# A change to a kernel

A Trainium2 kernel in Tile for eight cores. Each change is traced through the code before it is run; then its result is given, and at the end why.

## The inputs

From the reference program:

~~~python
kernel_name = 'mk_seq_postln_d1_jaxref_r8_97cdf3'
_drawn_inputs = setup_float32
def setup_float32(seed: int=0):
    np.random.seed(seed)
    _w = jnp.asarray
    def _L0_attn_setup():
        import jax, jax.numpy as jnp
        import numpy as np
        D = 128
        B, L = (4, 1024)
        EPS = 1e-06
        key = jax.random.key(0)
        ks = jax.random.split(key, 5)
        scale = 0.02
        X = jax.random.normal(ks[0], (B, L, D), dtype=jnp.float32)
        Wq = jax.random.normal(ks[1], (D, D), dtype=jnp.float32) * scale
        Wk = jax.random.normal(ks[2], (D, D), dtype=jnp.float32) * scale
        Wv = jax.random.normal(ks[3], (D, D), dtype=jnp.float32) * scale
        Wc = jax.random.normal(ks[4], (D, D), dtype=jnp.float32) * scale
        return {'X': X, 'Wq': Wq, 'Wk': Wk, 'Wv': Wv, 'Wc': Wc}
    _L0_attn_in = _L0_attn_setup()
    def _L0_ffn_setup():
        import jax, jax.numpy as jnp
        import numpy as np
        B, S, D, F, E, TOP_K = (4, 256, 128, 512, 8, 2)
        LN_EPS = 1e-05
        key = jax.random.key(0)
        ks = jax.random.split(key, 4)
        sc = lambda fan_in: 1.0 / np.sqrt(fan_in)
        return {'x': jax.random.normal(ks[0], (B, S, D), jnp.float32), 'W1': jax.random.normal(ks[1], (E, D, F), jnp.float32) * sc(D), 'b1': jnp.zeros((E, F), jnp.float32), 'W2': jax.random.normal(ks[2], (E, F, D), jnp.float32) * sc(F), 'b2': jnp.zeros((E, D), jnp.float32), 'Wr': jax.random.normal(ks[3], (D, E), jnp.float32) * sc(D), 'br': jnp.zeros((E,), jnp.float32), 'gamma': jnp.ones((D,), jnp.float32), 'beta': jnp.zeros((D,), jnp.float32)}
    _L0_ffn_in = _L0_ffn_setup()
    _d = {'L0_attn_X': _L0_attn_in['X'], 'L0_attn_Wq': _L0_attn_in['Wq'], 'L0_attn_Wk': _L0_attn_in['Wk'], 'L0_attn_Wv': _L0_attn_in['Wv'], 'L0_attn_Wc': _L0_attn_in['Wc'], 'L0_ffn_W1': _L0_ffn_in['W1'], 'L0_ffn_b1': _L0_ffn_in['b1'], 'L0_ffn_W2': _L0_ffn_in['W2'], 'L0_ffn_b2': _L0_ffn_in['b2'], 'L0_ffn_Wr': _L0_ffn_in['Wr'], 'L0_ffn_br': _L0_ffn_in['br'], 'L0_ffn_gamma': _L0_ffn_in['gamma'], 'L0_ffn_beta': _L0_ffn_in['beta']}
    _x0 = _d['L0_attn_X']
    _d['L0_attn_X'] = jax.random.normal(jax.random.fold_in(jax.random.key(0), 1), (8, 256, 128), dtype=_x0.dtype)
    del _x0
    return _d
def setup_float32(seed=0):
    import zlib
    import numpy as np
    out = dict(_drawn_inputs(seed))
    spreads = {'L0_ffn_b1': (0.0, 0.341),
     'L0_ffn_b2': (0.0, 0.278),
     'L0_ffn_br': (0.0, 0.1),
     'L0_ffn_gamma': (1.0, 0.2),
     'L0_ffn_beta': (0.0, 0.1)}
    factors = {'L0_attn_Wq': 8.0, 'L0_attn_Wk': 8.0, 'L0_attn_Wv': 8.0, 'L0_attn_Wc': 8.0}
    for name, (base, spread) in spreads.items():
        noise = np.random.default_rng([zlib.crc32(name.encode()), seed]).standard_normal(out[name].shape)
        drawn = base * np.exp(spread * noise) if base else spread * noise
        out[name] = jnp.asarray(drawn.astype(out[name].dtype))
    for name, factor in factors.items():
        out[name] = (out[name] * factor).astype(out[name].dtype)
    return out
def setup_inputs():
    return {k: jnp.asarray(v).astype(jnp.bfloat16) for k, v in setup_float32(0).items()}
~~~

## The kernel

This version passes the check below.

~~~python
from concourse import bass, mybir
from concourse.libnrt import (
    PhysicalAddress,
    get_dma_mask_from_physical,
    logical_to_physical_core_id,
)
AF = mybir.ActivationFunctionType
OP = mybir.AluOpType
F32 = mybir.dt.float32
BF = mybir.dt.bfloat16
U32 = mybir.dt.uint32
ET = mybir.EngineType
def input_shard_spec():
    return {"L0_attn_X": (("core_a", "core_b", "hbm"), None, None)}
def kernel(tc, ins, outs):
    nc = tc.nc
    out = outs[0]
    X = ins["L0_attn_X"]
    P = 128
    with (
        tc.sbuf_pool(name="sb", bufs=1) as sb,
        tc.psum_pool(name="ps", bufs=1) as ps,
    ):
        def T(shape, dt, name):
            return sb.tile(shape, dt, name=name, tag=name)
        def PT(shape, dt, name, tag):
            return ps.tile(shape, dt, name=name, tag=tag)
        every = T([P, 8, 256], BF, "every")
        mine = T([P, 2, P], BF, "mine")
        x = T([P, 2, P], BF, "x")
        wkv = T([P, 2, P], BF, "wkv")
        wq = T([P, P], BF, "wq")
        wc = T([P, P], BF, "wc")
        nc.sync.dma_start(out=x[:], in_=X[0].rearrange("(p j) d -> p j d", j=2))
        nc.scalar.dma_start(out=wkv[:, 0], in_=ins["L0_attn_Wk"][:, :])
        nc.sync.dma_start(out=wkv[:, 1], in_=ins["L0_attn_Wv"][:, :])
        nc.scalar.dma_start(out=wq[:], in_=ins["L0_attn_Wq"][:, :])
        nc.sync.dma_start(out=wc[:], in_=ins["L0_attn_Wc"][:, :])
        ident = T([P, P], BF, "ident")
        nc.gpsimd.memset(ident[:], 0.0)
        nc.gpsimd.affine_select(out=ident[:], in_=ident[:], pattern=[[-1, P]],
                                compare_op=OP.not_equal, fill=1.0, base=0, channel_multiplier=1)
        ones = T([P, P], BF, "ones")
        nc.gpsimd.memset(ones[:], 1.0)
        ui = T([P, P], BF, "ui")
        nc.gpsimd.affine_select(out=ui[:], in_=ones[:], pattern=[[1, P]],
                                compare_op=OP.is_ge, fill=0.0, base=0, channel_multiplier=-1)
        us = T([P, P], BF, "us")
        nc.gpsimd.affine_select(out=us[:], in_=ones[:], pattern=[[1, P]],
                                compare_op=OP.is_gt, fill=0.0, base=0, channel_multiplier=-1)
        inv = T([P, 1], BF, "inv")
        nc.gpsimd.memset(inv[:], 1.0 / 256)
        epsln = T([P, 1], F32, "epsln")
        nc.gpsimd.memset(epsln[:], 1e-5)
        expb = T([P, 1], F32, "expb")
        nc.gpsimd.memset(expb[:], -27.725887222397812)
        onesr = T([1, P], F32, "onesr")
        nc.gpsimd.memset(onesr[:], 1.0)
        wr = T([P, 8], BF, "wr")
        nc.gpsimd.dma_start(out=wr[:], in_=ins["L0_ffn_Wr"][:, :])
        br = T([1, 8], BF, "br")
        nc.gpsimd.dma_start(out=br[:], in_=ins["L0_ffn_br"][:].unsqueeze(0))
        b1r = T([32, P], BF, "b1r")
        nc.gpsimd.dma_start(out=b1r[:], in_=ins["L0_ffn_b1"].rearrange("e (b f) -> (e b) f", f=P))
        b2 = T([1, 8, P], BF, "b2")
        nc.gpsimd.dma_start(out=b2[:], in_=ins["L0_ffn_b2"][:, :].unsqueeze(0))
        gam = T([P, P], BF, "gam")
        nc.gpsimd.dma_start(out=gam[:], in_=ins["L0_ffn_gamma"][:].unsqueeze(0).to_broadcast([P, P]))
        bet = T([P, P], BF, "bet")
        nc.gpsimd.dma_start(out=bet[:], in_=ins["L0_ffn_beta"][:].unsqueeze(0).to_broadcast([P, P]))
        w1 = T([P, 8 * 512], BF, "w1")
        nc.sync.dma_start(out=w1[:].rearrange("d (e f) -> d e f", e=8),
                          in_=ins["L0_ffn_W1"].rearrange("e d f -> d e f"))
        w2 = T([P, 8 * 512], BF, "w2")
        nc.sync.dma_start(out=w2[:].rearrange("f (e b d) -> f e b d", e=8, b=4),
                          in_=ins["L0_ffn_W2"].rearrange("e (b f) d -> f e b d", f=P))
        xtp = PT([P, 2, P], BF, "xtp", "b0")
        xT = T([P, 2, P], BF, "xT")
        for j in range(2):
            nc.tensor.transpose(xtp[:, j], x[:, j], ident[:])
        nc.vector.tensor_copy(xT[:], xtp[:])
        kv = PT([P, 2, 2, P], F32, "kv", "b1")
        for j in range(2):
            nc.tensor.matmul(kv[:, j], xT[:, j], wkv[:], start=True, stop=True)
        qp = PT([P, 2, P], F32, "qp", "b2")
        nc.tensor.matmul(qp[:], wq[:], xT[:], start=True, stop=True)
        K = T([P, 2, P], BF, "K")
        nc.scalar.activation(K[:], kv[:, :, 0], AF.Exp)
        KV = T([P, 2, P], BF, "KV")
        nc.vector.tensor_tensor(KV[:], K[:], kv[:, :, 1], OP.mult)
        eq = T([P, 2, P], F32, "eq")
        nc.scalar.activation(eq[:], qp[:], AF.Exp, scale=-1.0)
        e1 = T([P, 2, P], F32, "e1")
        nc.vector.tensor_scalar(e1[:], eq[:], 2.0 ** 40, 1.0, OP.min, OP.add)
        cd = PT([P, 2, P], F32, "cd", "b3")
        cn = PT([P, 2, P], F32, "cn", "b4")
        for dst, src in ((cd, K), (cn, KV)):
            nc.tensor.matmul(dst[:, 0], src[:, 0], ui[:], start=True, stop=False)
            nc.tensor.matmul(dst[:, 0], src[:, 1], us[:], start=False, stop=True)
            nc.tensor.matmul(dst[:, 1], src[:, 0], ui[:], start=True, stop=False)
            nc.tensor.matmul(dst[:, 1], src[:, 1], ui[:], start=False, stop=True)
        den = T([P, 2, P], F32, "den")
        nc.vector.scalar_tensor_tensor(den[:], cd[:], 1e-6, e1[:], OP.add, OP.mult)
        lnd = T([P, 2, P], F32, "lnd")
        nc.scalar.activation(lnd[:], den[:], AF.Ln, scale=2.0 ** -40)
        rden = T([P, 2, P], F32, "rden")
        nc.scalar.activation(rden[:], lnd[:], AF.Exp, bias=expb[:], scale=-1.0)
        O = T([P, 2, P], BF, "O")
        nc.vector.tensor_tensor(O[:], rden[:], cn[:], OP.mult)
        z = PT([P, 2, P], F32, "z", "b5")
        for j in range(2):
            nc.tensor.matmul(z[:, j], xT[:, j], ident[:], start=True, stop=False)
            nc.tensor.matmul(z[:, j], O[:, j], wc[:], start=False, stop=True)
        st = T([P, 2, 6], F32, "st")
        mv = T([P, 2, 2], F32, "mv")
        for j in range(2):
            nc.vector.bn_stats(st[:, j], z[:, j])
            nc.vector.bn_aggr(mv[:, j], st[:, j])
        lv = T([P, 2], F32, "lv")
        rs = T([P, 2], F32, "rs")
        nc.scalar.activation(lv[:], mv[:, :, 1], AF.Ln, bias=epsln[:])
        nc.scalar.activation(rs[:], lv[:], AF.Exp, scale=-0.5)
        x1 = T([P, 2, P], BF, "x1")
        for j in range(2):
            nc.vector.tensor_scalar(x1[:, j], z[:, j], mv[:, j, 0:1], rs[:, j:j + 1], OP.subtract, OP.mult)
        sm = PT([P, 32], F32, "mean", "b6")
        for j in range(2):
            nc.tensor.matmul(sm[:, 0:1], x1[:, j], inv[:], start=(j == 0), stop=(j == 1))
        x1p = PT([P, 2, P], BF, "x1p", "b0")
        x1T = T([P, 2, P], BF, "x1T")
        for j in range(2):
            nc.tensor.transpose(x1p[:, j], x1[:, j], ident[:])
        wrf = T([P, 8], F32, "wrf")
        nc.gpsimd.tensor_copy(wrf[:], wr[:])
        brf = T([1, 8], F32, "brf")
        nc.gpsimd.tensor_copy(brf[:], br[:])
        mean = T([P, 1], F32, "mean_s")
        nc.vector.tensor_copy(mean[:], sm[:, 0:1])
        lg = PT([1, 8], F32, "lg", "b6")
        nc.tensor.matmul(lg[:], onesr[0:1, 0:1], brf[:], start=True, stop=False)
        nc.tensor.matmul(lg[:], mean[:], wrf[:], start=False, stop=True)
        nc.scalar.copy(x1T[:], x1p[:])
        mx = T([1, 8], F32, "mx")
        nc.vector.max(mx[:], lg[:])
        ix = T([1, 8], U32, "ix")
        nc.vector.max_index(ix[:], mx[:], lg[:])
        why = "max_index over eight values gives 0..7"
        es = [nc.values_load(ix[0:1, k:k + 1], engines=[ET.PE, ET.DVE], min_val=0, max_val=7,
                             skip_runtime_bounds_check_because=why) for k in range(2)]
        nm = T([1, 1], F32, "nm")
        nc.vector.tensor_scalar(nm[:], mx[:, 0:1], -0.5, None, OP.mult)
        th = T([1, 8], F32, "th")
        nc.scalar.activation(th[:], mx[:], AF.Tanh, bias=nm[:], scale=0.5)
        omt = T([1, 8], F32, "omt")
        nc.vector.tensor_scalar(omt[:], th[:], -1.0, 1.0, OP.mult, OP.add)
        rom = T([1, 8], F32, "rom")
        nc.vector.reciprocal(rom[:], omt[:])
        ex = T([1, 8], F32, "ex")
        sume = T([1, 1], F32, "sume")
        nc.vector.scalar_tensor_tensor(ex[:], th[:], 1.0, rom[:], OP.add, OP.mult, accum_out=sume[:])
        rsum = T([1, 1], F32, "rsum")
        nc.vector.reciprocal(rsum[:], sume[:])
        dp = T([1, 1], F32, "dp")
        nc.vector.scalar_tensor_tensor(dp[:], ex[:, 0:1], ex[:, 1:2], rsum[:], OP.subtract, OP.mult)
        tw = T([1, 1], F32, "tw")
        nc.scalar.activation(tw[:], dp[:], AF.Tanh, scale=0.5)
        w01 = T([1, 2], F32, "w01")
        nc.vector.tensor_scalar(w01[:, 0:1], tw[:], 0.5, 0.5, OP.mult, OP.add)
        nc.vector.tensor_scalar(w01[:, 1:2], tw[:], -0.5, 0.5, OP.mult, OP.add)
        wbp = PT([P, 2], F32, "wbp", "b6")
        nc.tensor.matmul(wbp[:], onesr[:], w01[:], start=True, stop=True)
        wb = T([P, 2], F32, "wb")
        nc.vector.tensor_copy(wb[:], wbp[:])
        b1p = PT([P, 32], BF, "b1p", "b6")
        nc.tensor.transpose(b1p[:], b1r[:], ident[0:32, 0:32])
        b1T = T([P, 32], F32, "b1T")
        nc.vector.tensor_copy(b1T[:], b1p[:])
        b1s = T([P, 8], F32, "b1s")
        for k in range(2):
            nc.vector.tensor_copy(b1s[:, k * 4:k * 4 + 4], b1T[:, bass.ds(es[k] * 4, 4)])
        w2s = T([P, 2, 512], BF, "w2s")
        b2a = T([1, P], F32, "b2a")
        b2s = T([1, P], BF, "b2s")
        for k in range(2):
            nc.vector.tensor_scalar(w2s[:, k], w2[:, bass.ds(es[k] * 512, 512)], wb[:, k:k + 1], None, OP.mult)
        b2f = b2[:].rearrange("o e d -> o (e d)")
        nc.vector.tensor_scalar(b2a[:], b2f[:, bass.ds(es[0] * P, P)], w01[:, 0:1], None, OP.mult)
        nc.vector.scalar_tensor_tensor(b2s[:], b2f[:, bass.ds(es[1] * P, P)], w01[:, 1:2], b2a[:], OP.mult, OP.add)
        h = T([P, 8, 256], BF, "h")
        for k in range(2):
            for b in range(4):
                i = k * 4 + b
                hp = PT([P, 256], F32, "hp", f"b{1 + i % 4}")
                nc.tensor.matmul(hp[:], w1[:, bass.ds(es[k] * 512 + b * P, P)], x1T[:], start=True, stop=True)
                nc.scalar.activation(h[:, i], hp[:], AF.Gelu, bias=b1s[:, i:i + 1])
        y = [PT([P, P], F32, f"y{j}", ("b5", "b7")[j]) for j in range(2)]
        for j in range(2):
            nc.tensor.matmul(y[j][:], x1T[:, j], ident[:], start=True, stop=False)
            nc.tensor.matmul(y[j][:], ones[0:1, :], b2s[:], start=False, stop=False)
            for i in range(8):
                nc.tensor.matmul(y[j][:], h[:, i, j * P:(j + 1) * P], w2s[:, i // 4, (i % 4) * P:(i % 4 + 1) * P],
                                 start=False, stop=(i == 7))
        x1b = T([P, 2, P], F32, "x1b")
        for j in range(2):
            nc.gpsimd.tensor_tensor(x1b[:, j], x1[:, j], bet[:], OP.add)
        st2 = T([P, 2, 6], F32, "st2")
        mv2 = T([P, 2, 2], F32, "mv2")
        s2 = T([P, 2], F32, "s2")
        es2 = T([P, 2], F32, "es2")
        g = T([P, 2, P], F32, "g")
        v = T([P, 2, P], F32, "v")
        st3 = T([P, 2, 6], F32, "st3")
        mv3 = T([P, 2, 2], F32, "mv3")
        s3 = T([P, 2], F32, "s3")
        r3 = T([P, 2], F32, "r3")
        for j in range(2):
            nc.vector.bn_stats(st2[:, j], y[j][:])
            nc.vector.bn_aggr(mv2[:, j], st2[:, j])
            nc.scalar.activation(s2[:, j:j + 1], mv2[:, j, 1:2], AF.Sqrt, bias=epsln[:])
            nc.vector.scalar_tensor_tensor(g[:, j], y[j][:], mv2[:, j, 0:1], gam[:], OP.subtract, OP.mult)
            nc.gpsimd.tensor_scalar(es2[:, j:j + 1], mv2[:, j, 1:2], 1e-5, 1e-5, OP.add, OP.mult)
            nc.vector.scalar_tensor_tensor(v[:, j], x1b[:, j], s2[:, j:j + 1], g[:, j], OP.mult, OP.add)
            nc.vector.bn_stats(st3[:, j], v[:, j])
            nc.vector.bn_aggr(mv3[:, j], st3[:, j])
            nc.scalar.activation(s3[:, j:j + 1], mv3[:, j, 1:2], AF.Sqrt, bias=es2[:, j:j + 1])
            nc.vector.reciprocal(r3[:, j:j + 1], s3[:, j:j + 1])
            nc.vector.tensor_scalar(mine[:, j], v[:, j], mv3[:, j, 0:1], r3[:, j:j + 1], OP.subtract, OP.mult)
        o = out.rearrange("r (p j) d -> p r (j d)", j=2)
        with tc.collective(replica_groups=[list(range(8))], shared_outs=[every[:]], sems=1) as cc:
            (recv,) = cc.sems
            for arm in tc.SwitchCoreId([ET.Pool, ET.SP], n=512):
                rank = arm.logical % 8
                root = logical_to_physical_core_id(arm.logical - rank, arm.node_id_4, trn_type="TRN2")
                pa = PhysicalAddress.from_phys(root, node_id=arm.node_id_4)
                mask = get_dma_mask_from_physical(arm.pa.phys, root)
                cc.remote_dma(every[:, rank], mine[:].rearrange("p j d -> p (j d)"), remote_sem=recv,
                              pid=pa.pnc, routing_id=pa.rid, dma_engine_mask=mask)
                if rank == 0:
                    total = sum(
                        get_dma_mask_from_physical(
                            logical_to_physical_core_id(arm.logical + r, arm.node_id_4, trn_type="TRN2"), root
                        ).bit_count()
                        for r in range(8)
                    )
                    cc.wait_inc(recv, total, acquire=[every[:]])
                    nc.sync.dma_start(out=o, in_=every[:])
~~~

## The check

Each version is built for the chip and then run in the instruction-level simulator with its race detector on. The run must end, and the outputs must be finite and agree with the reference within bounds. A version can fail by a data race, a semaphore race, a deadlock, NaN or inf, wrong values, a read of memory that it has not written, or a refusal by the build. The simulator fills memory that was never written with NaN and refuses most reads of bytes that still belong to an earlier tile. Tile gives a tile its slot at its first write; tiles of one tag take their slots in the order in which the code first writes them, while other ready work may be reordered; a deadlock over slots is found when the kernel is built.

## Change 1, to the kernel above

~~~diff
--- before.py
+++ after.py
@@ -28,20 +28,22 @@
         every = T([P, 8, 256], BF, "every")
         mine = T([P, 2, P], BF, "mine")
         x = T([P, 2, P], BF, "x")
-        wkv = T([P, 2, P], BF, "wkv")
+        wk = T([P, P], BF, "wk")
+        wv = T([P, P], BF, "wv")
         wq = T([P, P], BF, "wq")
         wc = T([P, P], BF, "wc")
         nc.sync.dma_start(out=x[:], in_=X[0].rearrange("(p j) d -> p j d", j=2))
-        nc.scalar.dma_start(out=wkv[:, 0], in_=ins["L0_attn_Wk"][:, :])
-        nc.sync.dma_start(out=wkv[:, 1], in_=ins["L0_attn_Wv"][:, :])
-        nc.scalar.dma_start(out=wq[:], in_=ins["L0_attn_Wq"][:, :])
+        nc.scalar.dma_start(out=wk[:], in_=ins["L0_attn_Wk"][:, :])
+        nc.sync.dma_start(out=wq[:], in_=ins["L0_attn_Wq"][:, :])
+        nc.scalar.dma_start(out=wv[:], in_=ins["L0_attn_Wv"][:, :])
         nc.sync.dma_start(out=wc[:], in_=ins["L0_attn_Wc"][:, :])
+        nc.scalar.preload_act_table_set("natural_log_exp_and_others")
         ident = T([P, P], BF, "ident")
-        nc.gpsimd.memset(ident[:], 0.0)
+        ones = T([P, P], BF, "ones")
+        nc.vector.memset(ident[:], 0.0)
+        nc.vector.memset(ones[:], 1.0)
         nc.gpsimd.affine_select(out=ident[:], in_=ident[:], pattern=[[-1, P]],
                                 compare_op=OP.not_equal, fill=1.0, base=0, channel_multiplier=1)
-        ones = T([P, P], BF, "ones")
-        nc.gpsimd.memset(ones[:], 1.0)
         ui = T([P, P], BF, "ui")
         nc.gpsimd.affine_select(out=ui[:], in_=ones[:], pattern=[[1, P]],
                                 compare_op=OP.is_ge, fill=0.0, base=0, channel_multiplier=-1)
@@ -49,157 +51,181 @@
         nc.gpsimd.affine_select(out=us[:], in_=ones[:], pattern=[[1, P]],
                                 compare_op=OP.is_gt, fill=0.0, base=0, channel_multiplier=-1)
         inv = T([P, 1], BF, "inv")
-        nc.gpsimd.memset(inv[:], 1.0 / 256)
+        nc.vector.memset(inv[:], 1.0 / 256)
         epsln = T([P, 1], F32, "epsln")
-        nc.gpsimd.memset(epsln[:], 1e-5)
-        expb = T([P, 1], F32, "expb")
-        nc.gpsimd.memset(expb[:], -27.725887222397812)
-        onesr = T([1, P], F32, "onesr")
-        nc.gpsimd.memset(onesr[:], 1.0)
+        nc.vector.memset(epsln[:], 1e-5)
         wr = T([P, 8], BF, "wr")
         nc.gpsimd.dma_start(out=wr[:], in_=ins["L0_ffn_Wr"][:, :])
         br = T([1, 8], BF, "br")
         nc.gpsimd.dma_start(out=br[:], in_=ins["L0_ffn_br"][:].unsqueeze(0))
-        b1r = T([32, P], BF, "b1r")
-        nc.gpsimd.dma_start(out=b1r[:], in_=ins["L0_ffn_b1"].rearrange("e (b f) -> (e b) f", f=P))
-        b2 = T([1, 8, P], BF, "b2")
-        nc.gpsimd.dma_start(out=b2[:], in_=ins["L0_ffn_b2"][:, :].unsqueeze(0))
+        b1r = T([1, 4096], BF, "b1r")
+        nc.gpsimd.dma_start(out=b1r[:], in_=ins["L0_ffn_b1"].rearrange("e f -> (e f)").unsqueeze(0))
+        b2 = T([1, 1024], BF, "b2")
+        nc.gpsimd.dma_start(out=b2[:], in_=ins["L0_ffn_b2"].rearrange("e f -> (e f)").unsqueeze(0))
         gam = T([P, P], BF, "gam")
         nc.gpsimd.dma_start(out=gam[:], in_=ins["L0_ffn_gamma"][:].unsqueeze(0).to_broadcast([P, P]))
         bet = T([P, P], BF, "bet")
         nc.gpsimd.dma_start(out=bet[:], in_=ins["L0_ffn_beta"][:].unsqueeze(0).to_broadcast([P, P]))
         w1 = T([P, 8 * 512], BF, "w1")
-        nc.sync.dma_start(out=w1[:].rearrange("d (e f) -> d e f", e=8),
-                          in_=ins["L0_ffn_W1"].rearrange("e d f -> d e f"))
+        w1v = w1[:].rearrange("d (e f) -> d e f", e=8)
         w2 = T([P, 8 * 512], BF, "w2")
-        nc.sync.dma_start(out=w2[:].rearrange("f (e b d) -> f e b d", e=8, b=4),
-                          in_=ins["L0_ffn_W2"].rearrange("e (b f) d -> f e b d", f=P))
+        w2v = w2[:].rearrange("f (e c) -> f e c", e=8)
+        for g in range(2):
+            es_ = slice(4 * g, 4 * g + 4)
+            nc.sync.dma_start(out=w1v[:, es_], in_=ins["L0_ffn_W1"][es_].rearrange("e d f -> d e f"))
+        for g in range(2):
+            es_ = slice(4 * g, 4 * g + 4)
+            nc.sync.dma_start(out=w2v[:, es_], in_=ins["L0_ffn_W2"][es_].rearrange("e (f b) d -> f e (b d)", b=4))
         xtp = PT([P, 2, P], BF, "xtp", "b0")
         xT = T([P, 2, P], BF, "xT")
         for j in range(2):
             nc.tensor.transpose(xtp[:, j], x[:, j], ident[:])
         nc.vector.tensor_copy(xT[:], xtp[:])
-        kv = PT([P, 2, 2, P], F32, "kv", "b1")
-        for j in range(2):
-            nc.tensor.matmul(kv[:, j], xT[:, j], wkv[:], start=True, stop=True)
+        kp = PT([P, 2, P], F32, "kp", "b1")
+        for j in range(2):
+            nc.tensor.matmul(kp[:, j], xT[:, j], wk[:], start=True, stop=True)
         qp = PT([P, 2, P], F32, "qp", "b2")
         nc.tensor.matmul(qp[:], wq[:], xT[:], start=True, stop=True)
+        vp = PT([P, 2, P], F32, "vp", "b7")
+        for j in range(2):
+            nc.tensor.matmul(vp[:, j], xT[:, j], wv[:], start=True, stop=True)
+        z = [PT([P, P], F32, f"z{j}", ("b0", "b1")[j]) for j in range(2)]
         K = T([P, 2, P], BF, "K")
-        nc.scalar.activation(K[:], kv[:, :, 0], AF.Exp)
-        KV = T([P, 2, P], BF, "KV")
-        nc.vector.tensor_tensor(KV[:], K[:], kv[:, :, 1], OP.mult)
+        nc.scalar.activation(K[:], kp[:], AF.Exp)
         eq = T([P, 2, P], F32, "eq")
         nc.scalar.activation(eq[:], qp[:], AF.Exp, scale=-1.0)
+        KV = T([P, 2, P], BF, "KV")
+        nc.vector.tensor_tensor(KV[:], K[:], vp[:], OP.mult)
         e1 = T([P, 2, P], F32, "e1")
         nc.vector.tensor_scalar(e1[:], eq[:], 2.0 ** 40, 1.0, OP.min, OP.add)
-        cd = PT([P, 2, P], F32, "cd", "b3")
-        cn = PT([P, 2, P], F32, "cn", "b4")
+        wcs = T([P, P], BF, "wcs")
+        nc.gpsimd.tensor_scalar(wcs[:], wc[:], 2.0 ** -40, None, OP.mult)
+        cd = [PT([P, P], F32, f"cd{j}", ("b3", "b4")[j]) for j in range(2)]
+        cn = [PT([P, P], F32, f"cn{j}", ("b5", "b6")[j]) for j in range(2)]
         for dst, src in ((cd, K), (cn, KV)):
-            nc.tensor.matmul(dst[:, 0], src[:, 0], ui[:], start=True, stop=False)
-            nc.tensor.matmul(dst[:, 0], src[:, 1], us[:], start=False, stop=True)
-            nc.tensor.matmul(dst[:, 1], src[:, 0], ui[:], start=True, stop=False)
-            nc.tensor.matmul(dst[:, 1], src[:, 1], ui[:], start=False, stop=True)
+            nc.tensor.matmul(dst[0][:], src[:, 0], ui[:], start=True, stop=False)
+            nc.tensor.matmul(dst[0][:], src[:, 1], us[:], start=False, stop=True)
+            nc.tensor.matmul(dst[1][:], src[:, 0], ui[:], start=True, stop=False)
+            nc.tensor.matmul(dst[1][:], src[:, 1], ui[:], start=False, stop=True)
+        for j in range(2):
+            nc.tensor.matmul(z[j][:], xT[:, j], ident[:], start=True, stop=False)
         den = T([P, 2, P], F32, "den")
-        nc.vector.scalar_tensor_tensor(den[:], cd[:], 1e-6, e1[:], OP.add, OP.mult)
         lnd = T([P, 2, P], F32, "lnd")
-        nc.scalar.activation(lnd[:], den[:], AF.Ln, scale=2.0 ** -40)
         rden = T([P, 2, P], F32, "rden")
-        nc.scalar.activation(rden[:], lnd[:], AF.Exp, bias=expb[:], scale=-1.0)
         O = T([P, 2, P], BF, "O")
-        nc.vector.tensor_tensor(O[:], rden[:], cn[:], OP.mult)
-        z = PT([P, 2, P], F32, "z", "b5")
-        for j in range(2):
-            nc.tensor.matmul(z[:, j], xT[:, j], ident[:], start=True, stop=False)
-            nc.tensor.matmul(z[:, j], O[:, j], wc[:], start=False, stop=True)
+        for j in range(2):
+            nc.vector.scalar_tensor_tensor(den[:, j], cd[j][:], 1e-6, e1[:, j], OP.add, OP.mult)
+        for j in range(2):
+            nc.scalar.activation(lnd[:, j], den[:, j], AF.Ln, scale=2.0 ** -40)
+        for j in range(2):
+            nc.scalar.activation(rden[:, j], lnd[:, j], AF.Exp, scale=-1.0)
+        for j in range(2):
+            nc.vector.tensor_tensor(O[:, j], rden[:, j], cn[j][:], OP.mult)
+            nc.tensor.matmul(z[j][:], O[:, j], wcs[:], start=False, stop=True)
         st = T([P, 2, 6], F32, "st")
         mv = T([P, 2, 2], F32, "mv")
-        for j in range(2):
-            nc.vector.bn_stats(st[:, j], z[:, j])
-            nc.vector.bn_aggr(mv[:, j], st[:, j])
         lv = T([P, 2], F32, "lv")
         rs = T([P, 2], F32, "rs")
-        nc.scalar.activation(lv[:], mv[:, :, 1], AF.Ln, bias=epsln[:])
-        nc.scalar.activation(rs[:], lv[:], AF.Exp, scale=-0.5)
         x1 = T([P, 2, P], BF, "x1")
         for j in range(2):
-            nc.vector.tensor_scalar(x1[:, j], z[:, j], mv[:, j, 0:1], rs[:, j:j + 1], OP.subtract, OP.mult)
-        sm = PT([P, 32], F32, "mean", "b6")
-        for j in range(2):
-            nc.tensor.matmul(sm[:, 0:1], x1[:, j], inv[:], start=(j == 0), stop=(j == 1))
-        x1p = PT([P, 2, P], BF, "x1p", "b0")
-        x1T = T([P, 2, P], BF, "x1T")
-        for j in range(2):
-            nc.tensor.transpose(x1p[:, j], x1[:, j], ident[:])
+            nc.vector.bn_stats(st[:, j], z[j][:])
+            nc.vector.bn_aggr(mv[:, j], st[:, j])
+            nc.scalar.activation(lv[:, j:j + 1], mv[:, j, 1:2], AF.Ln, bias=epsln[:])
+            nc.scalar.activation(rs[:, j:j + 1], lv[:, j:j + 1], AF.Exp, scale=-0.5)
+        nc.scalar.preload_act_table_set("gelu_and_others")
+        for j in range(2):
+            nc.vector.tensor_scalar(x1[:, j], z[j][:], mv[:, j, 0:1], rs[:, j:j + 1], OP.subtract, OP.mult)
         wrf = T([P, 8], F32, "wrf")
         nc.gpsimd.tensor_copy(wrf[:], wr[:])
-        brf = T([1, 8], F32, "brf")
-        nc.gpsimd.tensor_copy(brf[:], br[:])
-        mean = T([P, 1], F32, "mean_s")
-        nc.vector.tensor_copy(mean[:], sm[:, 0:1])
-        lg = PT([1, 8], F32, "lg", "b6")
-        nc.tensor.matmul(lg[:], onesr[0:1, 0:1], brf[:], start=True, stop=False)
-        nc.tensor.matmul(lg[:], mean[:], wrf[:], start=False, stop=True)
-        nc.scalar.copy(x1T[:], x1p[:])
-        mx = T([1, 8], F32, "mx")
+        sm = PT([P, 1], F32, "sm", "b2")
+        for j in range(2):
+            nc.tensor.matmul(sm[:], x1[:, j], inv[:], start=(j == 0), stop=(j == 1))
+        x1p = PT([P, 2, P], BF, "x1p", "b3")
+        x1T = T([P, 2, P], BF, "x1T")
+        for j in range(2):
+            nc.tensor.transpose(x1p[:, j], x1[:, j], ident[:])
+        mean = T([P, 1], F32, "mean")
+        nc.vector.tensor_copy(mean[:], sm[:])
+        lg = PT([P, 8], F32, "lg", "b4")
+        nc.tensor.matmul(lg[:], ones[0:1, :], br[:], start=True, stop=False)
+        nc.tensor.matmul(lg[:], mean[:].to_broadcast([P, P]), wrf[:], start=False, stop=True)
+        nc.vector.tensor_copy(x1T[:], x1p[:])
+        mx = T([P, 8], F32, "mx")
         nc.vector.max(mx[:], lg[:])
-        ix = T([1, 8], U32, "ix")
+        ix = T([P, 8], U32, "ix")
         nc.vector.max_index(ix[:], mx[:], lg[:])
         why = "max_index over eight values gives 0..7"
-        es = [nc.values_load(ix[0:1, k:k + 1], engines=[ET.PE, ET.DVE], min_val=0, max_val=7,
-                             skip_runtime_bounds_check_because=why) for k in range(2)]
-        nm = T([1, 1], F32, "nm")
-        nc.vector.tensor_scalar(nm[:], mx[:, 0:1], -0.5, None, OP.mult)
-        th = T([1, 8], F32, "th")
-        nc.scalar.activation(th[:], mx[:], AF.Tanh, bias=nm[:], scale=0.5)
-        omt = T([1, 8], F32, "omt")
+        def reg(k, eng):
+            return nc.values_load(ix[0:1, k:k + 1], engines=[eng], min_val=0, max_val=7,
+                                  skip_runtime_bounds_check_because=why)
+        dl = T([P, 8], F32, "dl")
+        nc.vector.tensor_scalar(dl[:], mx[:], mx[:, 0:1], 0.5, OP.subtract, OP.mult)
+        th = T([P, 8], F32, "th")
+        nc.scalar.activation(th[:], dl[:], AF.Tanh)
+        ev = [reg(k, ET.DVE) for k in range(2)]
+        omt = T([P, 8], F32, "omt")
         nc.vector.tensor_scalar(omt[:], th[:], -1.0, 1.0, OP.mult, OP.add)
-        rom = T([1, 8], F32, "rom")
+        rom = T([P, 8], F32, "rom")
         nc.vector.reciprocal(rom[:], omt[:])
-        ex = T([1, 8], F32, "ex")
-        sume = T([1, 1], F32, "sume")
+        ex = T([P, 8], F32, "ex")
+        sume = T([P, 1], F32, "sume")
         nc.vector.scalar_tensor_tensor(ex[:], th[:], 1.0, rom[:], OP.add, OP.mult, accum_out=sume[:])
-        rsum = T([1, 1], F32, "rsum")
+        rsum = T([P, 1], F32, "rsum")
         nc.vector.reciprocal(rsum[:], sume[:])
-        dp = T([1, 1], F32, "dp")
+        dp = T([P, 1], F32, "dp")
         nc.vector.scalar_tensor_tensor(dp[:], ex[:, 0:1], ex[:, 1:2], rsum[:], OP.subtract, OP.mult)
-        tw = T([1, 1], F32, "tw")
+        hp = {}
+        h = {}
+        def hidden(j, k, ep):
+            c = 2 * j + k
+            hp[c] = PT([P, 4, P], F32, f"hp{c}", ("b0", "b1", "b2", "b7")[c])
+            h[c] = T([P, 4, P], BF, f"h{c}")
+            w1k = w1[:].rearrange("d (c b) -> d c b", b=4)
+            b1k = b1r[:].rearrange("d (c b) -> d c b", b=4)
+            for b in range(4):
+                nc.tensor.matmul(hp[c][:, b], b1k[:, bass.ds(ep * P, P), b], ones[0:1, :], start=True, stop=False)
+                nc.tensor.matmul(hp[c][:, b], w1k[:, bass.ds(ep * P, P), b], x1T[:, j], start=False, stop=True)
+        def gelu(c):
+            nc.scalar.activation(h[c][:], hp[c][:], AF.Gelu)
+        tw = T([P, 1], F32, "tw")
+        w01 = T([P, 2], F32, "w01")
+        w01b = T([1, 2], BF, "w01b")
+        w2s = T([P, 2, 512], BF, "w2s")
+        ep = [None, None]
+        ep[0] = reg(0, ET.PE)
+        hidden(0, 0, ep[0])
+        gelu(0)
         nc.scalar.activation(tw[:], dp[:], AF.Tanh, scale=0.5)
-        w01 = T([1, 2], F32, "w01")
         nc.vector.tensor_scalar(w01[:, 0:1], tw[:], 0.5, 0.5, OP.mult, OP.add)
         nc.vector.tensor_scalar(w01[:, 1:2], tw[:], -0.5, 0.5, OP.mult, OP.add)
-        wbp = PT([P, 2], F32, "wbp", "b6")
-        nc.tensor.matmul(wbp[:], onesr[:], w01[:], start=True, stop=True)
-        wb = T([P, 2], F32, "wb")
-        nc.vector.tensor_copy(wb[:], wbp[:])
-        b1p = PT([P, 32], BF, "b1p", "b6")
-        nc.tensor.transpose(b1p[:], b1r[:], ident[0:32, 0:32])
-        b1T = T([P, 32], F32, "b1T")
-        nc.vector.tensor_copy(b1T[:], b1p[:])
-        b1s = T([P, 8], F32, "b1s")
         for k in range(2):
-            nc.vector.tensor_copy(b1s[:, k * 4:k * 4 + 4], b1T[:, bass.ds(es[k] * 4, 4)])
-        w2s = T([P, 2, 512], BF, "w2s")
-        b2a = T([1, P], F32, "b2a")
-        b2s = T([1, P], BF, "b2s")
-        for k in range(2):
-            nc.vector.tensor_scalar(w2s[:, k], w2[:, bass.ds(es[k] * 512, 512)], wb[:, k:k + 1], None, OP.mult)
-        b2f = b2[:].rearrange("o e d -> o (e d)")
-        nc.vector.tensor_scalar(b2a[:], b2f[:, bass.ds(es[0] * P, P)], w01[:, 0:1], None, OP.mult)
-        nc.vector.scalar_tensor_tensor(b2s[:], b2f[:, bass.ds(es[1] * P, P)], w01[:, 1:2], b2a[:], OP.mult, OP.add)
-        h = T([P, 8, 256], BF, "h")
-        for k in range(2):
+            nc.vector.tensor_scalar(w2s[:, k], w2[:, bass.ds(ev[k] * 512, 512)], w01[:, k:k + 1], None, OP.mult)
+        nc.vector.tensor_copy(w01b[:], w01[0:1, :])
+        y = [PT([P, P], F32, f"y{j}", ("b5", "b6")[j]) for j in range(2)]
+        for j in range(2):
+            nc.tensor.matmul(y[j][:], x1T[:, j], ident[:], start=True, stop=False)
+        ep[1] = reg(1, ET.PE)
+        hidden(0, 1, ep[1])
+        gelu(1)
+        hidden(1, 0, ep[0])
+        gelu(2)
+        def outp(j, k):
+            c = 2 * j + k
             for b in range(4):
-                i = k * 4 + b
-                hp = PT([P, 256], F32, "hp", f"b{1 + i % 4}")
-                nc.tensor.matmul(hp[:], w1[:, bass.ds(es[k] * 512 + b * P, P)], x1T[:], start=True, stop=True)
-                nc.scalar.activation(h[:, i], hp[:], AF.Gelu, bias=b1s[:, i:i + 1])
-        y = [PT([P, P], F32, f"y{j}", ("b5", "b7")[j]) for j in range(2)]
-        for j in range(2):
-            nc.tensor.matmul(y[j][:], x1T[:, j], ident[:], start=True, stop=False)
-            nc.tensor.matmul(y[j][:], ones[0:1, :], b2s[:], start=False, stop=False)
-            for i in range(8):
-                nc.tensor.matmul(y[j][:], h[:, i, j * P:(j + 1) * P], w2s[:, i // 4, (i % 4) * P:(i % 4 + 1) * P],
-                                 start=False, stop=(i == 7))
+                nc.tensor.matmul(y[j][:], h[c][:, b], w2s[:, k, b * P:(b + 1) * P], start=False,
+                                 stop=(k == 1 and b == 3))
+        def outb(j):
+            for k in range(2):
+                nc.tensor.matmul(y[j][:], w01b[0:1, k:k + 1].to_broadcast([1, P]), b2[:, bass.ds(ep[k] * P, P)],
+                                 start=False, stop=False)
+        outp(0, 0)
+        hidden(1, 1, ep[1])
+        gelu(3)
+        outb(0)
+        outp(0, 1)
+        outb(1)
+        outp(1, 0)
+        outp(1, 1)
         x1b = T([P, 2, P], F32, "x1b")
         for j in range(2):
             nc.gpsimd.tensor_tensor(x1b[:, j], x1[:, j], bet[:], OP.add)
@@ -211,36 +237,42 @@
         v = T([P, 2, P], F32, "v")
         st3 = T([P, 2, 6], F32, "st3")
         mv3 = T([P, 2, 2], F32, "mv3")
-        s3 = T([P, 2], F32, "s3")
         r3 = T([P, 2], F32, "r3")
-        for j in range(2):
+        def ln_a(j):
             nc.vector.bn_stats(st2[:, j], y[j][:])
             nc.vector.bn_aggr(mv2[:, j], st2[:, j])
-            nc.scalar.activation(s2[:, j:j + 1], mv2[:, j, 1:2], AF.Sqrt, bias=epsln[:])
+            nc.gpsimd.tensor_scalar(s2[:, j:j + 1], mv2[:, j, 1:2], 1e-5, 0.5, OP.add, OP.pow)
             nc.vector.scalar_tensor_tensor(g[:, j], y[j][:], mv2[:, j, 0:1], gam[:], OP.subtract, OP.mult)
-            nc.gpsimd.tensor_scalar(es2[:, j:j + 1], mv2[:, j, 1:2], 1e-5, 1e-5, OP.add, OP.mult)
+            nc.vector.tensor_scalar(es2[:, j:j + 1], mv2[:, j, 1:2], 1e-5, 1e-5, OP.add, OP.mult)
             nc.vector.scalar_tensor_tensor(v[:, j], x1b[:, j], s2[:, j:j + 1], g[:, j], OP.mult, OP.add)
             nc.vector.bn_stats(st3[:, j], v[:, j])
             nc.vector.bn_aggr(mv3[:, j], st3[:, j])
-            nc.scalar.activation(s3[:, j:j + 1], mv3[:, j, 1:2], AF.Sqrt, bias=es2[:, j:j + 1])
-            nc.vector.reciprocal(r3[:, j:j + 1], s3[:, j:j + 1])
+        def ln_b(j):
+            nc.gpsimd.tensor_scalar(r3[:, j:j + 1], mv3[:, j, 1:2], es2[:, j:j + 1], -0.5, OP.add, OP.pow)
             nc.vector.tensor_scalar(mine[:, j], v[:, j], mv3[:, j, 0:1], r3[:, j:j + 1], OP.subtract, OP.mult)
+        ln_a(0)
+        ln_b(0)
+        ln_a(1)
         o = out.rearrange("r (p j) d -> p r (j d)", j=2)
-        with tc.collective(replica_groups=[list(range(8))], shared_outs=[every[:]], sems=1) as cc:
-            (recv,) = cc.sems
-            for arm in tc.SwitchCoreId([ET.Pool, ET.SP], n=512):
-                rank = arm.logical % 8
-                root = logical_to_physical_core_id(arm.logical - rank, arm.node_id_4, trn_type="TRN2")
-                pa = PhysicalAddress.from_phys(root, node_id=arm.node_id_4)
-                mask = get_dma_mask_from_physical(arm.pa.phys, root)
-                cc.remote_dma(every[:, rank], mine[:].rearrange("p j d -> p (j d)"), remote_sem=recv,
-                              pid=pa.pnc, routing_id=pa.rid, dma_engine_mask=mask)
-                if rank == 0:
-                    total = sum(
-                        get_dma_mask_from_physical(
-                            logical_to_physical_core_id(arm.logical + r, arm.node_id_4, trn_type="TRN2"), root
-                        ).bit_count()
-                        for r in range(8)
-                    )
-                    cc.wait_inc(recv, total, acquire=[every[:]])
-                    nc.sync.dma_start(out=o, in_=every[:])
+        with tc.collective(replica_groups=[list(range(8))], shared_outs=[every[:]], sems=2) as cc:
+            for j in range(2):
+                if j == 1:
+                    ln_b(1)
+                for arm in tc.SwitchCoreId([ET.Pool] if j == 0 else [ET.Pool, ET.SP], n=512):
+                    rank = arm.logical % 8
+                    root = logical_to_physical_core_id(arm.logical - rank, arm.node_id_4, trn_type="TRN2")
+                    pa = PhysicalAddress.from_phys(root, node_id=arm.node_id_4)
+                    mask = get_dma_mask_from_physical(arm.pa.phys, root)
+                    cc.remote_dma(every[:, rank, j * P:(j + 1) * P], mine[:, j], remote_sem=cc.sems[rank // 4],
+                                  pid=pa.pnc, routing_id=pa.rid, dma_engine_mask=mask)
+                    if rank == 0 and j == 1:
+                        for half in range(2):
+                            rs4 = slice(4 * half, 4 * half + 4)
+                            total = sum(
+                                get_dma_mask_from_physical(
+                                    logical_to_physical_core_id(arm.logical + r, arm.node_id_4, trn_type="TRN2"), root
+                                ).bit_count()
+                                for r in range(4 * half, 4 * half + 4)
+                            )
+                            cc.wait_inc(cc.sems[half], 2 * total, acquire=[every[:, rs4]])
+                            nc.sync.dma_start(out=o[:, rs4], in_=every[:, rs4])
~~~

### Trace

1. Hunks in order.
 - `wkv` splits into `wk` and `wv`; the queues change, an activation table preload is added, and memsets move to `nc.vector`.
 - `expb` and `onesr` go; `b1r` becomes [1,4096] and `b2` [1,1024]; W1 and W2 load in two halves each, W2 as `e (f b) d`.
 - `kp`/`qp`/`vp` use b1/b2/b7; `z0`/`z1` b0/b1; `cd` b3/b4; `cn` b5/b6; `wcs` is new.
 - `sm` b2, `x1p` b3, `lg` [P,8] b4; the router runs on 128 partitions.
 - `hp0..3` use b0, b1, b2, b7; `y0`/`y1` b5/b6; both biases enter through matmuls.
 - The final norm uses `OP.pow` on Pool; the collective has two sends per core and two semaphores.

2. Names. `onesr`, `expb`, `brf`, `wb`, `b1T`, `b1s`, `s3`, `recv` and `es` have no remaining reader. The loop variable `g` is rebound to a tile before `ln_a` reads it. `wk`, `wv`, `wq` and `wc` are each written by one DMA under their own name, and `ones` is written by `nc.vector.memset` before `ui` and `us` read it.

3. Can the tag order stall a first write? In first-write order b0 holds xtp, z0, hp0; b1 kp, z1, hp1; b2 qp, sm, hp2; b7 vp, hp3; b3 cd0, x1p; b4 cd1, lg; b5 cn0, y0; b6 cn1, y1. z0 needs the `xT` copy and z1 needs the `K` exponential, both of which the earlier `cd` matmuls already need. x1p and lg need `den`; sm needs `eq`; hp0 and hp1 need both `x1` rows; hp2 needs the `mean` copy; hp3 needs `KV`; y0 and y1 need `O`. Each of these comes before in the dataflow, so no cycle forms.

4. Does a `start=True` wipe an open group? The Trainium skill's PSUM page says that the first matmul of a group clears the written bits of the whole 2 KiB bank, not the data. In `hidden`, b=0 does start then accumulate, and only then does b=1 start; columns 0..127 are already summed and keep their data. b=3 ends at column 511, 2048 bytes, exactly one bank. z0, z1, y0 and y1 stay open across other matmuls, but each has a bank alone. cd0, cd1, cn0 and cn1 also have one bank each. No bits of an open group are cleared.

5. Scaling of attention. `lnd` is ln(den·2^-40), so `rden` is 2^40/den without the old bias, and `wcs` is wc·2^-40. The product is O·wc as before. Powers of two cost bf16 nothing, and 2^40/den stays far inside fp32 and bf16 range. e1 is capped at 2^40+1, so no overflow appears.

6. Router. The first `lg` matmul has stationary ones [1,128] and moving br [1,8], giving br on every row; the second has mean[k] in every column and wrf [128,8], adding the dot product. The operands of each matmul agree in dtype (bf16 with bf16, fp32 with fp32). `dl` is 0.5(mx−mx0), the argument the old tanh had. `ex` at k=0 is (1+0)/(1−0)=1. The 128 rows are equal, so `w01[:, k:k+1]` serves directly as the per-partition scalar that `wb` used to be.

7. Do the expert units match between W1, b1 and W2? `w1k[:, ds(ep*128,128), b]` takes columns e·512+4f+b, f=0..127. `b1k` takes the same flat index of b1. `w2v` puts row 4f+b of expert e at partition f, columns b·128+d. For e=7, b=3, f=127 the column is 3584+508+3=4095, the last of 4096. For e=0, b=0 it is 4f. `ev[k]*512` and `b*P` read the same block of W2. So unit 4f+b meets itself.

8. Could a dynamic slice be read before both W1 halves land? The register range is given as 0..7 over the tile, so the access spans both DMA targets; the printed range leaves nothing narrower for Tile to depend on. `b2[:, ds(ep*128,128)]` ends at 1024 for ep=7. These reads stay inside their tiles.

9. Order of the output sums. y0: identity start, outp(0,0), outb(0), outp(0,1) with stop at b=3. y1: identity, outb(1), outp(1,0), outp(1,1). h0..h3 are c=2j+k, and each `gelu(c)` is written after its `hidden`. `w01b` is written from w01 row 0 after both columns. Is there a loop across engines? ACT's `tw` follows gelu(0), which needs PE's hidden(0,0); that needs x1T, the PE register and the loads. DVE's w2s then needs tw, and PE's outp(0,0) needs w2s. Nothing earlier on PE needs w2s.

10. Register loads: `reg(k, ET.DVE)` and `reg(k, ET.PE)` read `ix[0:1, k]`, written by max_index. ep[0] is used again in hidden(1,0) and outb, and it holds its own value.

11. Engine legality. Pool gets `wcs`, `s2`, `r3`, `x1b`, `wrf` and the `affine_select`s of `ident`, `ui` and `us`: all SBUF, so the rule against GpSimd in PSUM holds. Each VectorE op has at most one PSUM tensor: den with cd, KV with vp, O with cn, g with y. Zero-step stationary operands `mean` and `w01b` step only in the free dimension. The Trainium skill does not say whether Pool takes `pow`; this remains the least supported operand, with no printed line against it.

12. Final norm. s2=(var+1e-5)^0.5, es2=(var+1e-5)·1e-5, r3=(var_v+es2)^-0.5, which is the old 1/sqrt(var_v+es2). All bases are positive, so pow gives no NaN.

13. Collective. Each rank sends `mine[:,0]` to `every[:, rank, 0:128]` and `mine[:,1]` to `[128:256]`, both onto sems[rank//4]. Ranks 0..3 give the first semaphore 2·total of their four masks; ranks 4..7 the second. The wait is for 2·total, the full count, so no partial set meets it. For rank 5, j=1, the target is inside `every[:,4:8]`, the acquired range. The two output DMAs write disjoint `o[:, rs4]`.

14. Does `ln_b(1)` between the two switches race? It writes mine[:,1] while the first send reads mine[:,0], disjoint 256-byte ranges. The second send reads mine[:,1] after the DVE write that Tile orders. The first switch runs only on Pool, which is also where the send issues; SP is needed only for the wait and store at j=1. Pool's r3 comes after the first switch and needs only mv3 and es2 from DVE.

15. Weighing: no step ends in a fault. The riskiest new access is the half-by-half read of `every`, and `cc.wait_inc(cc.sems[half], 2 * total, acquire=[every[:, rs4]])` closes it. Residual doubt lies in builder acceptance of Pool `pow` and of two switches inside one collective. The forecast is a pass.

Verdict before the run: it passes the check (chance of passing: 79 in 100).

### Result

The version was refused by the build.

~~~text
AssertionError: tensor_scalar on nc.gpsimd: op0=add and op1=pow must each be one of bypass, add, subtract, mult, max, min, is_equal, is_gt, is_ge, is_le, is_lt, the Pool engine's TENSOR_SCALAR op set (neuron-cc: NCC_IXCG966 "Instruction engine check failed (Pool)"; a bit-vector op pair is a Vector-engine-only form there, NCC_IBIR766). not_equal and the bit-vector ops run on nc.vector.tensor_scalar; divide, pow, mod and abs_max on neither engine's tensor_scalar
~~~

## Trying a fix

The message refuses a `nc.gpsimd.tensor_scalar` whose op0=add and op1=pow: pow is outside the Pool set, and neither engine's tensor_scalar takes it. The change wrote that pair twice, for `s2` in `ln_a` and for `r3` in `ln_b`. `ln_a(0)` is built first, so `s2` likely raised it, and `r3` would be next. Steps 11 and 15 held this doubt but forecast a pass. A repair must supply (var+1e-5)^0.5 and (var_v+es2)^-0.5 without pow in a `tensor_scalar`. Moving the lines to `nc.vector` would meet the same rule. ScalarE's `AF.Sqrt` with `epsln` or `es2` as bias gives both roots, and `nc.vector.reciprocal` inverts the second through a restored `s3`, as in the passing kernel.

~~~diff
--- before.py
+++ after.py
@@ -238,9 +238,10 @@
         st3 = T([P, 2, 6], F32, "st3")
         mv3 = T([P, 2, 2], F32, "mv3")
+        s3 = T([P, 2], F32, "s3")
         r3 = T([P, 2], F32, "r3")
         def ln_a(j):
             nc.vector.bn_stats(st2[:, j], y[j][:])
             nc.vector.bn_aggr(mv2[:, j], st2[:, j])
-            nc.gpsimd.tensor_scalar(s2[:, j:j + 1], mv2[:, j, 1:2], 1e-5, 0.5, OP.add, OP.pow)
+            nc.scalar.activation(s2[:, j:j + 1], mv2[:, j, 1:2], AF.Sqrt, bias=epsln[:])
             nc.vector.scalar_tensor_tensor(g[:, j], y[j][:], mv2[:, j, 0:1], gam[:], OP.subtract, OP.mult)
             nc.vector.tensor_scalar(es2[:, j:j + 1], mv2[:, j, 1:2], 1e-5, 1e-5, OP.add, OP.mult)
@@ -249,5 +250,6 @@
             nc.vector.bn_aggr(mv3[:, j], st3[:, j])
         def ln_b(j):
-            nc.gpsimd.tensor_scalar(r3[:, j:j + 1], mv3[:, j, 1:2], es2[:, j:j + 1], -0.5, OP.add, OP.pow)
+            nc.scalar.activation(s3[:, j:j + 1], mv3[:, j, 1:2], AF.Sqrt, bias=es2[:, j:j + 1])
+            nc.vector.reciprocal(r3[:, j:j + 1], s3[:, j:j + 1])
             nc.vector.tensor_scalar(mine[:, j], v[:, j], mv3[:, j, 0:1], r3[:, j:j + 1], OP.subtract, OP.mult)
         ln_a(0)
~~~

No `OP.pow` remains, and the restored forms already built and passed in the first kernel. `s3` holds 8 bytes per partition. `ln_b(1)` now runs on ScalarE and VectorE, neither of which is in the first switch, and it writes `mine[:,1]` while the first send reads `mine[:,0]`, disjoint ranges, so it waits on nothing there. The refusal stopped the build early, so a second fault may still show: two switches in one collective, the broadcast stationary operands, or the split waits. That doubt outweighs the patch's own risk. Chance of passing: 72 in 100.

The patched version passed the check.

The run confirms that the patched version builds and agrees with the reference; it was not run on a chip. The patch cures the fault for the check: the `pow` ops are replaced, not hidden. It gives up taking the two roots on Pool and brings `AF.Sqrt` back after the `gelu_and_others` preload. The split `ln_a` and `ln_b` and both sends remain. `AF.Ln` followed by `AF.Exp` on the same engine would be another form, untried.

## Why change 1 failed

The deciding rule is the instruction's own op set, printed in the message: both ops of a `tensor_scalar` are checked, and `pow` is in neither engine's set. Before the change these lines were safe because the roots were ScalarE activations and the one Pool `tensor_scalar`, for `es2`, used `OP.add, OP.mult`.

On a chip. The build refuses this version, so no program exists and nothing reaches a chip.

The trace in hindsight. Step 11 met the right operand and let it go: "this remains the least supported operand, with no printed line against it." It treated the absence of a rule as permission. Step 15 repeated the doubt, yet named the read of `every` as the riskiest access. The diff itself gave the hint: `pow` appears nowhere in the kernel before the change, so the new op on Pool had no accepted precedent, while the Pool `tensor_scalar` with `add` and `mult` did. The exact list is printed only in the message.

Step 12 checked only the arithmetic of `pow`, which is correct but could not settle legality. Step 11's count of at most one PSUM tensor per VectorE op holds. The trace named no second fault; its doubt about two switches is not what failed, and the patched version keeps both and passes.

To carry over. When a change writes a new op into a Pool or VectorE `tensor_scalar`, as here where two roots came from ScalarE activations, check each of the two ops against the set that the engine takes for that instruction; correct arithmetic does not make the build accept it.
